# A change to a kernel

A Trainium2 kernel in raw Bass. Each change is traced through the code before it is run; then its result is given, and at the end why.

## The inputs

From the reference program:

~~~python
kernel_name = 'mk_xattn_ffn_d2_seqx_r8_a0d6be'
~~~

The reference program's inputs, by name, type and shape:

~~~text
x: float32 [32, 64, 256]
ctx_2048: float32 [32, 64, 256]
L0_xattn_W_q: float32 [64, 512]
L0_xattn_W_kv: float32 [64, 1024]
L0_xattn_W_out: float32 [512, 64]
L0_xattn_b_out: float32 [64]
L0_ffn_Wg: float32 [256, 8]
L0_ffn_W1: float32 [8, 256, 352]
L0_ffn_W3: float32 [8, 256, 352]
L0_ffn_W2: float32 [8, 352, 256]
L0_ffn_sw1: float32 [256, 352]
L0_ffn_sw3: float32 [256, 352]
L0_ffn_sw2: float32 [352, 256]
L1_xattn_wq: float32 [256, 2048]
L1_xattn_wk: float32 [256, 512]
L1_xattn_wv: float32 [256, 512]
L1_xattn_wo: float32 [2048, 256]
L1_xattn_wk_ctx: float32 [256, 512]
L1_xattn_wv_ctx: float32 [256, 512]
L1_xattn_q_norm_w: float32 [128]
L1_xattn_k_norm_w: float32 [128]
L1_ffn_gate_w: float32 [256, 8]
L1_ffn_w_gate: float32 [8, 256, 176]
L1_ffn_w_up: float32 [8, 256, 176]
L1_ffn_w_down: float32 [8, 176, 256]
~~~

## The kernel

This version passes the check below. Parts that the changes do not touch are left out, as marked.

~~~python
from contextlib import ExitStack
import numpy as np
import concourse.bass as bass
from concourse import mybir
F32 = mybir.dt.float32
F32R = mybir.dt.float32r
I32 = mybir.dt.int32
ALU = mybir.AluOpType
ACT = mybir.ActivationFunctionType
AX = mybir.AxisListType
P = 128
NB = 32
S = 64
D = 256
TILES = NB * S // P
# ... lines 16 to 32 left out
        if not any(sem is other for other in live):
            pool.sem_clear(sem)
def wait(eng, sem, value):
    if isinstance(value, int) and value <= 0:
        return
    eng.wait_ge(sem, value)
class Turns:
    def __init__(self, body, steps, lag, peeled=1):
        self.body, self.steps, self.lag, self.peeled = body, steps, lag, peeled
    def exists(self, i, j):
        return not isinstance(i, int) or 0 <= self.body * i + j < self.steps
    def at_most(self, value, limit):
        return min(value, limit) if isinstance(value, int) else value
    def run(self, eng, step):
        turns = self.steps // self.body
        for i in range(self.peeled):
            for j in range(self.body):
                step(i, j)
        with eng.Fori(self.peeled, turns - 1) as i:
            for j in range(self.body):
                step(i, j)
        for j in range(self.body):
            step(turns - 1, j)
        for j in range(self.lag):
            step(turns + j // self.body, j % self.body)
# ... lines 58 to 61 left out
def first_weights(nc, W_q, W_kv, W_out, b_out, x, x_all, stats, ident, score_w, out_w, bias0, gates, gates_loaded, load_ahead):
    scale = float(E0) ** -0.5
    with ExitStack() as ctx:
# ... lines 65 to 79 left out
        stored = s.sem("stored")
        with nc.Block() as block:
# ... lines 82 to 120 left out
            def _(dve):
# ... lines 122 to 130 left out
                for odd in range(2):
                    nc.vector.tensor_scalar(a_w[:, :, odd * E0:(odd + 1) * E0], ps_a[:, odd, 0:4, :], scale, None,
                                            ALU.mult).then_inc(stored, 1)
                dve.wait_ge(stored, 2)
                nc.vector.tensor_copy(score_w[:, :, 0, :], a_w[:]).then_inc(stored, 1)
                dve.wait_ge(stored, 3)
                nc.vector.tensor_tensor(score_w[:, :, 1, :], a_w[:], score_w[:, :, 0, :], ALU.subtract).then_inc(stored, 1)
                for odd in range(2):
                    r = slice(odd * E0, (odd + 1) * E0)
                    nc.vector.tensor_copy(out_w[r, :, :], ps_b[r, odd, 0:4, :]).then_inc(stored, 1)
# ... lines 141 to 173 left out
def first_attention(nc, ctx_in, ctx_tile, ctx_twice, ctx_loaded, x_all, stats, mean_var, rstd, ident, score_w, out_w, bias0, room, prefetch):
    with ExitStack() as ctx:
# ... lines 176 to 216 left out
        turn = Turns(BODY0, STEPS0, 7)
        exists = turn.exists
        def tile_of(i, j):
            return 2 * i + j // UNITS
        with nc.Block() as block:
# ... lines 222 to 229 left out
            def _(pool):
# ... lines 231 to 244 left out
                def step(i, j):
                    if exists(i, j):
                        normalise(i, j)
                    b = j % UNITS - CTX_AT
                    if b in (0, 1) and exists(i, j - b + UNITS - CTX_AT):
                        part_context(i, j - b + UNITS - CTX_AT, b)
# ... lines 251 to 254 left out
                turn.run(pool, step)
            @block.tensor
            def _(pe):
                def project(i, j):
# ... lines 259 to 261 left out
                    if (j - 3) % UNITS == 7:
                        wait(pe, ctxT_ready, turn.at_most(tile_of(i, j - 3) + 2, TILES))
# ... lines 264 to 314 left out
                def output(i, j):
# ... lines 316 to 318 left out
                    pe.wait_ge(q_ready, turn.at_most(2 * (BODY0 * i + j + 8), 2 * STEPS0))
# ... lines 320 to 325 left out
                def step(i, j):
                    if exists(i, j):
                        score(i, j)
                    if exists(i, j - 3):
                        turn_probs(i, j - 3)
                    if exists(i, j - 4):
                        values(i, j - 4)
                    if (j - 5) % UNITS == UNITS - 1 and exists(i, j - 5):
                        output(i, j - 5)
                    if j % UNITS == 6 and exists(i, j + UNITS):
                        turn_context(i, j + UNITS)
                    if exists(i, j + 3):
                        project(i, j + 3)
# ... lines 339 to 341 left out
                turn.run(pe, step)
            @block.scalar
            def _(act):
                def copy_context(i, j):
# ... lines 346 to 349 left out
                    nc.scalar.copy(ctx_T[:, j // UNITS % 2].rearrange("p k c -> p (k c)"), ps_q[:, 1, :]).then_inc(ctxT_ready, 1)
                def keep_x_high(i, j):
# ... lines 352 to 354 left out
                    for b in range(2):
                        r = slice(b * S, (b + 1) * S)
                        nc.scalar.copy(x_split[r, k, b, :], xn[r, k, :]).then_inc(x_high, 1)
                def keep_q_high(i, j):
# ... lines 359 to 361 left out
                    nc.scalar.copy(q_split[0:E0, j % 4, 0, :], ps_q[0:E0, 0, :]).then_inc(q_high_a, 1)
# ... lines 363 to 371 left out
                def copy_turned(i, j):
# ... lines 373 to 375 left out
                    nc.scalar.copy(probs_T[:, j % 2, 0], ps_pT[:, 0]).then_inc(turned_a, 1)
                def copy_heads(i, j):
# ... lines 378 to 380 left out
                    nc.scalar.copy(heads[j // UNITS % 2][:, b, j // 2 % 4, :], ps_o[:]).then_inc(heads_ready, 1)
                def step(i, j):
                    if j % UNITS == 7 and exists(i, j + UNITS):
                        copy_context(i, j + UNITS)
                    if exists(i, j + 2):
                        keep_q_high(i, j + 2)
                    if exists(i, j - 1):
                        exponents(i, j - 1)
                    if exists(i, j - 3):
                        copy_turned(i, j - 3)
                    if exists(i, j - 4):
                        copy_heads(i, j - 4)
                    if j % UNITS == 1 and exists(i, j + UNITS):
                        keep_x_high(i, j + UNITS)
# ... lines 395 to 398 left out
                turn.run(act, step)
            @block.vector
            def _(dve):
# ... lines 402 to 441 left out
                def update(i, j):
                    t = tile_of(i, j)
                    dve.wait_ge(out_done, t + 1)
                    dve.wait_ge(q_high_a, turn.at_most(BODY0 * i + j + 9, STEPS0))
# ... lines 446 to 451 left out
                def step(i, j):
                    if (j - 6) % UNITS == UNITS - 1 and exists(i, j - 6):
                        update(i, j - 6)
                    if exists(i, j + 2):
                        part_q(i, j + 2)
                    if (j - 7) % UNITS == UNITS - 1 and exists(i, j - 7):
                        take_stats(i, j - 7)
                    if exists(i, j):
                        maxima(i, j)
                    if exists(i, j - 1):
                        denominators(i, j - 1)
                    if exists(i, j - 3):
                        copy_turned(i, j - 3)
                    if j % UNITS == 0 and exists(i, j + UNITS):
                        normalise_rows(i, j + UNITS)
                    if j % UNITS == 2 and exists(i, j + UNITS):
                        part_rows(i, j + UNITS)
# ... lines 469 to 472 left out
                turn.run(dve, step)
E = 8
HID0 = 352
CHUNKS0 = [(0, 128), (128, 128), (256, 96)]
CAP = NB * S // E
SLOTS = E * CAP
FAR = 2 * SLOTS
def load_first_experts(eng, W1, W3, W2, w13, w2, loaded):
    for k in range(2):
        rows = slice(k * P, (k + 1) * P)
        for h, w in enumerate((W1, W3)):
            eng.dma_start(w13[:, k, :, h * HID0:(h + 1) * HID0],
                          w[:, rows, :].rearrange("e p h -> p e h")).then_inc(loaded, 16)
# ... lines 486 to 488 left out
def load_shared_expert(eng, sw1, sw3, sw2, s13, s2, loaded):
    for k in range(2):
        for h, w in enumerate((sw1, sw3)):
            eng.dma_start(s13[:, k, h * HID0:(h + 1) * HID0], w[k * P:(k + 1) * P, :]).then_inc(loaded, 16)
# ... lines 493 to 495 left out
def logits_stage(nc, label, x_all, mean_var, rstd, ident, gate_w, gates_loaded, logits, xn_all=None, loads=None):
    with ExitStack() as ctx:
        s = Scope(nc, ctx)
        rows = s.sb(f"rows_{label}", [P, 2, D])
        xT = s.sb(f"xT_{label}", [P, 2, D])
        ps_x = s.ps(f"ps_x_{label}", [P, 2, 512])
        ps_l = s.ps(f"ps_l_{label}", [P, 512])
        rows_ready = s.sem(f"rows_ready_{label}")
        kept = s.sem(f"kept_{label}")
        turned = s.sem(f"rows_turned_{label}")
        xT_ready = s.sem(f"xT_ready_{label}")
        logits_done = s.sem(f"logits_done_{label}")
        logits_kept = s.sem(f"logits_kept_{label}")
        turn = Turns(2, TILES, 1, 2)
        exists = turn.exists
        with nc.Block() as block:
# ... lines 512 to 514 left out
            def _(dve):
                def step(i, j):
                    if exists(i, j):
                        t = 2 * i + j
                        wait(dve, turned, t - 1)
                        nc.vector.tensor_scalar(rows[:, j, :], x_all[:, t, :], mean_var[:, t, 0:1],
                                                column(rstd, t), ALU.subtract, ALU.mult).then_inc(rows_ready, 1)
                        if xn_all is not None:
                            dve.wait_ge(rows_ready, t + 1)
                            nc.vector.tensor_copy(xn_all[:, t, :], rows[:, j, :]).then_inc(kept, 1)
                turn.run(dve, step)
# ... lines 526 to 528 left out
            def _(pe):
                if gates_loaded is not None:
                    pe.wait_ge(gates_loaded, 32)
                def step(i, j):
                    if exists(i, j):
                        t = 2 * i + j
                        pe.wait_ge(rows_ready, t + 1)
                        wait(pe, xT_ready, t - 1)
                        for k in range(2):
                            last = nc.tensor.transpose(ps_x[:, j, k * P:(k + 1) * P], rows[:, j, k * P:(k + 1) * P], ident[:])
                        last.then_inc(turned, 1)
                    if exists(i, j - 1):
                        t, m = 2 * i + j - 1, (j - 1) % 2
                        pe.wait_ge(xT_ready, t + 1)
                        for k in range(2):
                            last = nc.tensor.matmul(ps_l[:, E * t:E * t + E] if isinstance(t, int) else ps_l[:, bass.ds(E * t, E)],
                                                    xT[:, m, k * P:(k + 1) * P], gate_w[:, k, :],
                                                    start=(k == 0), stop=(k == 1))
                        last.then_inc(logits_done, 1)
                turn.run(pe, step)
            @block.scalar
            def _(act):
                def step(i, j):
                    if exists(i, j):
                        t = 2 * i + j
                        act.wait_ge(turned, t + 1)
                        wait(act, logits_done, t - 1)
                        nc.scalar.copy(xT[:, j, :], ps_x[:, j, 0:D]).then_inc(xT_ready, 1)
                turn.run(act, step)
# ... lines 558 to 574 left out
def first_routing(nc, logits, scatter_at, gather_at, gate, whole, parts, whole_loaded):
    with ExitStack() as ctx:
# ... lines 577 to 608 left out
        with nc.Block() as block:
# ... lines 610 to 614 left out
                               allow_small_or_imprecise_dtypes=True).then_inc(consts, 1)
                nc.gpsimd.memset(ones[:], 1.0).then_inc(made, 1)
                pool.wait_ge(made, 1)
                nc.gpsimd.affine_select(out=upto[:], in_=ones[:], compare_op=ALU.is_ge, fill=0.0, base=0,
                                        pattern=[[1, P]], channel_multiplier=-1).then_inc(consts, 1)
                for n, (w, h, r) in enumerate(pieces):
                    pool.wait_ge(high_made, n + 1)
                    nc.gpsimd.tensor_tensor(r, w, h, ALU.subtract).then_inc(low_made, 1)
            @block.vector
            def _(dve):
                link = Chain(dve, chain)
                dve.wait_ge(consts, 3)
                pick_first(link, nc, from_eight, logits, best, ranked, rank, one_hot)
                nc.vector.tensor_copy(one_hot_b[:], one_hot[:]).then_inc(hot_ready, 1)
                nc.vector.tensor_tensor(shifted[:], logits[:], wide(best[:]), ALU.subtract).then_inc(shift_ready, 1)
                dve.wait_ge(exp_done, 1)
                link(nc.vector.tensor_reduce(total[:], shifted[:], AX.X, ALU.add))
                link(nc.vector.reciprocal(gate[:], total[:]))
                dve.wait_ge(counted, 1)
                link(nc.vector.tensor_tensor(ranked[:], one_hot[:], ps_c[:, 0:TILES * E].rearrange("p (t e) -> p t e", e=E),
                                             ALU.mult))
                link(nc.vector.tensor_reduce(pos[:], ranked[:], AX.X, ALU.add))
                link(nc.vector.tensor_scalar(keep[:], pos[:], float(CAP), None, ALU.is_le))
                link(nc.vector.tensor_tensor(gate[:], gate[:], keep[:], ALU.mult))
                link(nc.vector.tensor_scalar(slot[:], rank[:], float(CAP), float(E * CAP - 1), ALU.mult, ALU.add))
                link(nc.vector.tensor_tensor(slot[:], slot[:], pos[:], ALU.add))
                link(nc.vector.tensor_tensor(idx[:, 0, :], slot[:], far[:], ALU.subtract))
                link(nc.vector.tensor_tensor(idx[:, 0, :], idx[:, 0, :], keep[:], ALU.mult))
                link(nc.vector.tensor_tensor(idx[:, 0, :], idx[:, 0, :], far[:], ALU.add))
                link(nc.vector.tensor_scalar(idx[:, 1, :], slot[:], float(-(SLOTS - 1)), None, ALU.add))
                link(nc.vector.tensor_tensor(idx[:, 1, :], idx[:, 1, :], keep[:], ALU.mult))
                link(nc.vector.tensor_scalar(idx[:, 1, :], idx[:, 1, :], float(SLOTS - 1), None, ALU.add))
                link(nc.vector.tensor_copy(scatter_at[:], idx[:, 0, :]))
                link(nc.vector.tensor_copy(gather_at[:], idx[:, 1, :]))
            @block.scalar
            def _(act):
                act.wait_ge(whole_loaded, SHARED_EXPERT_LOADED)
                for w, h, _ in pieces:
                    nc.scalar.copy(h, w).then_inc(high_made, 1)
                act.wait_ge(shift_ready, 1)
                nc.scalar.activation(shifted[:], shifted[:], ACT.Exp).then_inc(exp_done, 1)
            @block.tensor
            def _(pe):
                pe.wait_ge(hot_ready, 1)
                pe.wait_ge(consts, 3)
                hot = one_hot_b[:].rearrange("p t e -> p (t e)")
                last = nc.tensor.matmul(ps_c[:, 0:TILES * E], upto[:], hot, start=True, stop=False)
                for back in range(1, TILES):
                    last = nc.tensor.matmul(ps_c[:, back * E:TILES * E], ones[:], hot[:, 0:(TILES - back) * E],
                                            start=False, stop=(back == TILES - 1))
                last.then_inc(counted, 1)
def first_ffn(nc, label, ident, weights, weights_loaded=None, x_all=None, mean_var=None, rstd=None, table=None,
              results=None, loads=None, extra_pool=None, sems=None):
    split = table is None
    passes = ((0, 0), (0, 1), (1, 0)) if split else ((0, 0),)
    parts = ("high", "low") if split else ("whole",)
    dt = F32R if split else F32
    w13_of, w2_of = weights
    with ExitStack() as ctx:
        s = Scope(nc, ctx, sems)
        rows = s.sb(f"rows_{label}", [P, 2, D])
        xT = [s.sb(f"xT_{part}_{label}", [P, 2, D], dt) for part in parts]
        hid = s.sb(f"hid_{label}", [P, 2, HID0])
        hT = [s.sb(f"hT_{part}_{label}", [P, 2, 3, P], dt) for part in parts]
        y = s.sb(f"y_{label}", [P, 2, D])
        ps_x = s.ps(f"ps_x_{label}", [P, 512])
        ps_h = s.ps(f"ps_h_{label}", [P, 2, 2, 512])
        ps_hT = s.ps(f"ps_hT_{label}", [P, 512])
        ps_y = s.ps(f"ps_y_{label}", [P, 512])
        rows_ready = [s.sem(f"rows_ready{k}_{label}") for k in range(2)]
        rows_turned = s.sem(f"rows_turned_{label}")
        xT_ready = s.sem(f"xT_ready_{label}")
        xT_high = s.sem(f"xT_high_{label}") if split else None
        hT_high = s.sem(f"hT_high_{label}") if split else None
        h_done = s.sem(f"h_done_{label}")
        silu_ready = s.sem(f"silu_ready_{label}")
        hid_ready = s.sem(f"hid_ready_{label}")
        hid_turned = s.sem(f"hid_turned_{label}")
        hT_ready = s.sem(f"hT_ready_{label}")
        y_done = s.sem(f"y_done_{label}")
# ... lines 695 to 701 stand in the diff
            @block.sync
            def _(sp):
# ... lines 704 to 760 stand in the diff
                    if exists(i, j):
                        turn_rows(i, j)
                    if exists(i, j - 2):
                        turn_hidden(i, j - 2)
                    if exists(i, j - 1):
                        hidden(i, j - 1)
                    if exists(i, j - 2):
                        down(i, j - 2)
                if weights_loaded is not None:
                    pe.wait_ge(*weights_loaded)
                turn.run(pe, step)
            @block.scalar
# ... lines 773 to 792 stand in the diff
                                             ACT.Silu).then_inc(silu_ready, 1)
                turn.run(act, step)
# ... lines 795 to 811 stand in the diff
                def step(i, j):
                    if split and exists(i, j + 1):
                        stage_rows(i, j + 1)
                    if split and exists(i, j):
                        part_rows(i, j)
# ... lines 817 to 833 stand in the diff
def first_experts(nc, x_all, mean_var, rstd, ident, gate_w, gates_loaded, shared_weights, w13, w2, loaded, q_w, kv_w,
                  load_projections, table, results, table_zeroed,
                  gather_at, gate, sems, prefetch, live):
    with ExitStack() as ctx:
        s = Scope(nc, ctx, sems)
        xn_all = q_w[:].rearrange("p k n -> p (k n)").rearrange("p (t n) -> p t n", t=TILES)
        room = kv_w[:].rearrange("p w k n -> p (w k n)")
        s13 = room[:, 0:4 * HID0].rearrange("p (k n) -> p k n", k=2)
        s2 = room[:, 4 * HID0:4 * HID0 + 3 * D].rearrange("p (c n) -> p c n", c=3)
        shared_parts = [(s.sb(f"s13_{part}", [P, 2, 2 * HID0], F32R), s.sb(f"s2_{part}", [P, 3, D], F32R))
                        for part in ("high", "low")]
        logits = s.sb("logits_f", [P, TILES, E])
        scatter_at = s.sb("scatter_at", [P, TILES], I32)
        shared_loaded = s.sem("shared_loaded")
        scattered = s.sem("scattered")
        def loads(sp):
            load_shared_expert(sp, *shared_weights, s13, s2, shared_loaded)
            prefetch(sp)
        logits_stage(nc, "f", x_all, mean_var, rstd, ident, gate_w, gates_loaded, logits, xn_all, loads)
        first_routing(nc, logits, scatter_at, gather_at, gate, (s13, s2), shared_parts, shared_loaded)
        def scatter(pool):
            pool.wait_ge(table_zeroed, 16 * TILES)
            for t in range(TILES):
                nc.gpsimd.indirect_dma_start(out=table, out_offset=bass.IndirectOffsetOnAxis(ap=scatter_at[:, t:t + 1], axis=0),
                                             in_=xn_all[:, t, :], in_offset=None,
                                             bounds_check=SLOTS - 1, oob_is_err=False).then_inc(scattered, 16)
            pool.wait_ge(scattered, 16 * TILES)
        def load_next(sp):
            sp.wait_ge(scattered, 16 * TILES)
            load_projections(sp)
        first_ffn(nc, "shared", ident, (lambda e, k, w: shared_parts[w][0][:, k, :], lambda e, c, w: shared_parts[w][1][:, c, :]),
                  x_all=x_all, mean_var=mean_var, rstd=rstd, loads=load_next, extra_pool=scatter, sems=sems)
        before = len(SPENT)
        first_ffn(nc, "experts", ident, (lambda e, k, _: w13[:, k, e, :], lambda e, c, _: w2[:, c, e, :]),
                  (loaded, FIRST_EXPERTS_LOADED), table=table.rearrange("(n p) d -> n p d", p=P), results=results.rearrange("(n p) d -> n p d", p=P),
                  extra_pool=lambda pool: clear_spent(pool, before, (loaded, *live)), sems=sems)
H1 = 16
GROUPS = 4
DH = 128
HG = H1 // GROUPS
KEYS = 2 * S
BODY1 = 2 * GROUPS
STEPS1 = TILES * GROUPS
RMS_EPS = 1e-6
MASKED = -1e30
def load_second_projections(eng, wq, wk, wv, wk_ctx, wv_ctx, q_w, kv_w, loaded):
    eng.dma_start(q_w[:], wq.rearrange("(k p) n -> p k n", p=P)).then_inc(loaded, 16)
    for n, w in enumerate((wk_ctx, wk, wv_ctx, wv)):
        eng.dma_start(kv_w[:, n], w.rearrange("(k p) n -> p k n", p=P)).then_inc(loaded, 16)
def load_second_output(eng, wo, o_w, loaded):
    for n in range(2):
        eng.dma_start(o_w[:, 8 * n:8 * n + 8], wo[n * 1024:(n + 1) * 1024].rearrange("(h p) n -> p h n", p=P)).then_inc(loaded, 16)
SECOND_ATTENTION_LOADED = 16 * 7
def between_layers(nc, x_all, stats, mean_var, rstd, results, gather_at, gate, rope, q_norm, k_norm, tables, mask,
                   q_w, kv_w, loaded, q_parts, kv_parts, load_ahead, live):
    before = len(SPENT)
    with ExitStack() as ctx:
        s = Scope(nc, ctx)
        results_got = s.sb("results_got", [P, TILES, D])
        std = s.sb("std_c", [P, TILES])
        angle = s.sb("rope_angle", [P, 2, DH])
        w = s.sb("rope_w", [P, 2, DH])
        gathered = [s.sem(f"gathered{t}") for t in range(TILES)]
        added = s.sem("experts_added")
        stats_done = s.sem("stats_done_c")
        var_done = s.sem("var_done_c")
        eps_done = s.sem("eps_done_c")
        sqrt_done = s.sem("sqrt_done_c")
        angle_loaded = s.sem("angle_loaded")
        zeros = s.sem("mask_zero")
        steps = s.sem("rope_steps")
        masked = s.sem("mask_made")
        high_made = s.sem("weights_high")
        low_made = s.sem("weights_low")
        pieces = [[a[:, 1024 * n:1024 * (n + 1)] for a in group]
                  for group in ([a[:].rearrange("p k n -> p (k n)") for a in (q_w, *q_parts)],
                                [a[:].rearrange("p w k n -> p (w k n)") for a in (kv_w, *kv_parts)])
                  for n in range(4)]
        POOL_PIECES = (6, 7)
        def low(eng, n):
# ... lines 914 to 916 left out
        with nc.Block() as block:
# ... lines 918 to 925 left out
            def _(pool):
# ... lines 927 to 933 left out
                for t in range(TILES):
                    nc.gpsimd.indirect_dma_start(out=results_got[:, t, :], out_offset=None, in_=results,
# ... lines 936 to 943 left out
            def _(act):
                act.wait_ge(loaded, SECOND_ATTENTION_LOADED)
                for whole, high, _ in pieces:
                    nc.scalar.copy(high, whole).then_inc(high_made, 1)
# ... lines 948 to 984 left out
def second_attention(nc, ctx_in, rows, ctx_loaded, x_all, stats, mean_var, rstd, ident, q_parts, kv_parts, q_w, kv_w, o_w, tables, mask):
    with ExitStack() as ctx:
# ... lines 987 to 1011 left out
        ps_y = s.ps("a_ps_y", [P, 512])
        ps_x = s.ps("a_ps_x", [P, 512])
# ... lines 1014 to 1040 left out
        turn = Turns(BODY1, STEPS1, GROUPS + 3)
        exists = turn.exists
# ... lines 1043 to 1047 left out
        with nc.Block() as block:
            @block.sync
            def _(sp):
                with sp.Fori(1, TILES // 2) as i:
                    for k in range(2):
                        sp.wait_ge(rows_turned, 2 * i + k - 1)
                        sp.dma_start(rows[:, k, 1, :], src_tile[:, 2 * i + k, :]).then_inc(ctx_loaded[k], 16)
            @block.gpsimd
            def _(pool):
# ... lines 1057 to 1072 left out
                def step(i, j):
                    if exists(i, j - 4):
                        normalise(i, j - 4)
                    if exists(i, j) and not is_v(j):
                        for n in range(2):
                            rope(i, j, n)
                turn.run(pool, step)
            @block.tensor
            def _(pe):
                def turn_rows(i, j):
# ... lines 1083 to 1086 left out
                    for a in range(2):
                        for c in range(2):
                            last = nc.tensor.transpose(ps_x[:, (2 * a + c) * P:(2 * a + c + 1) * P],
                                                       rows[:, k, a, c * P:(c + 1) * P], ident[:])
# ... lines 1091 to 1148 left out
                def output(i, j):
# ... lines 1150 to 1153 left out
                    for h in range(HG):
                        last = nc.tensor.matmul(ps_y[:, 0:D], heads[:, j % 2, h].rearrange("p b s -> p (b s)"),
# ... lines 1156 to 1158 left out
                def step(i, j):
                    if exists(i, j - 4):
                        score(i, j - 4)
                    if exists(i, j - 5):
                        turn_probs(i, j - 5)
                    if exists(i, j):
                        project(i, j, 0)
                    if exists(i, j - 5):
                        values(i, j - 5)
                    if exists(i, j - 1) and not is_v(j - 1):
                        turn_rope(i, j - 1, 0)
                    if j % GROUPS == 3 and exists(i, j + 1):
                        turn_rows(i, j + 1)
                    if exists(i, j):
                        project(i, j, 1)
                    if exists(i, j - 5):
                        output(i, j - 5)
                    if exists(i, j - 1) and not is_v(j - 1):
                        turn_rope(i, j - 1, 1)
                pe.wait_ge(ident_cast, 1)
                turn_rows(0, 0)
                turn.run(pe, step)
            @block.scalar
            def _(act):
                def copy_rows(i, j):
# ... lines 1184 to 1186 left out
                    nc.scalar.copy(rowsT[0][:, k].rearrange("p a c n -> p (a c n)"), ps_x[:]).then_inc(rows_high, 1)
                def keep_values(i, j, n):
# ... lines 1189 to 1191 left out
                    for b in range(2):
                        nc.scalar.copy(v[n * S:(n + 1) * S, k, b, :], ps_p[n][b * S:(b + 1) * S, :]).then_inc(v_kept[n], 1)
# ... lines 1194 to 1206 left out
                def keep_rope(i, j, n):
                    k, r = j // GROUPS % 2, rope_steps(i, j)
                    act.wait_ge(rope_turned[n], r + 1)
                    if j % GROUPS == 0:
                        nc.scalar.copy(kT[:, k, :, :, n * S:(n + 1) * S],
                                       ps_r[:].rearrange("p (g b s) -> p b g s", g=GROUPS, b=2)).then_inc(rope_kept[n], 1)
                    else:
                        g = 2 * (j % GROUPS - 2) + n
                        nc.scalar.copy(qT[:, k, g].rearrange("p b h s -> p h b s"),
# ... lines 1216 to 1224 left out
                def keep_heads(i, j):
# ... lines 1226 to 1228 left out
                    nc.scalar.copy(heads[:, m].rearrange("p h b s -> p b h s"), ps_o[:]).then_inc(heads_ready, 1)
                def step(i, j):
                    if exists(i, j - 4):
                        exponents(i, j - 4)
                    rope = exists(i, j) and not is_v(j)
                    if rope:
                        squares(i, j, 0)
                    elif exists(i, j):
                        keep_values(i, j, 0)
                    if exists(i, j - 5):
                        keep_heads(i, j - 5)
                    if exists(i, j - 1) and not is_v(j - 1):
                        keep_rope(i, j - 1, 0)
                    if rope:
                        inverse(i, j, 0)
                    if j % GROUPS == 3 and exists(i, j + 1):
                        copy_rows(i, j + 1)
                    if rope:
                        squares(i, j, 1)
                    elif exists(i, j):
                        keep_values(i, j, 1)
                    if exists(i, j - 1) and not is_v(j - 1):
                        keep_rope(i, j - 1, 1)
                    if rope:
                        inverse(i, j, 1)
# ... lines 1254 to 1256 left out
                turn.run(act, step)
            @block.vector
            def _(dve):
                def normalise_rows(i, j):
                    t, k = 2 * i + j // GROUPS, j // GROUPS % 2
                    wait(dve, rows_turned, t - 1)
                    nc.vector.tensor_scalar(rows[:, k, 0, :], x_all[:, t, :], mean_var[:, t, 0:1], column(rstd, t),
                                            ALU.subtract, ALU.mult).then_inc(xn_ready, 1)
                def part_rows(i, j):
                    t, k = 2 * i + j // GROUPS, j // GROUPS % 2
                    dve.wait_ge(rows_high, t + 1)
                    nc.vector.tensor_tensor(rowsT[1][:, k].rearrange("p a c n -> p (a c n)"), ps_x[:],
                                            rowsT[0][:, k].rearrange("p a c n -> p (a c n)"), ALU.subtract).then_inc(rowsT_ready, 1)
                def rotate(i, j, n):
# ... lines 1271 to 1278 left out
                    def table(which, lo, hi):
                        return tables[:, row, which, lo:hi].unsqueeze(1).to_broadcast([P, HG, hi - lo])
                    nc.vector.tensor_tensor(turned_cos[:, n], job, table(0, 0, DH), ALU.mult)
                    nc.vector.tensor_tensor(turned_sin[:, n, :, 0:half], job[:, :, half:DH], table(1, 0, half), ALU.mult)
                    nc.vector.tensor_tensor(turned_sin[:, n, :, half:DH], job[:, :, 0:half], table(1, half, DH),
# ... lines 1284 to 1299 left out
                def update(i, j):
                    t = 2 * i + j // GROUPS
                    dve.wait_ge(out_done, BODY1 * i + j + 1)
                    nc.vector.tensor_tensor(x_all[:, t, :], x_all[:, t, :], ps_y[:, 0:D], ALU.add).then_inc(x_updated, 1)
# ... lines 1304 to 1307 left out
                def step(i, j):
                    if exists(i, j - 4):
                        maxima(i, j - 4)
                    if exists(i, j - 5):
                        copy_probs(i, j - 5)
                    if exists(i, j - 4):
                        denominators(i, j - 4)
                    if exists(i, j) and not is_v(j):
                        rotate(i, j, 0)
                    if j % GROUPS == 2 and exists(i, j + 2):
                        normalise_rows(i, j + 2)
                    if j % GROUPS == 3 and exists(i, j + 1):
                        part_rows(i, j + 1)
                    if exists(i, j) and not is_v(j):
                        rotate(i, j, 1)
                    if (j - 5) % GROUPS == GROUPS - 1 and exists(i, j - 5):
                        update(i, j - 5)
                    if (j - 6) % GROUPS == GROUPS - 1 and exists(i, j - 6):
                        take_stats(i, j - 6)
                normalise_rows(0, 0)
                part_rows(0, 0)
                turn.run(dve, step)
# ... lines 1330 to 1346 left out
def second_routing(nc, logits, combine, w_gu, gu_parts, gu_loaded, high_made, low_made):
    with ExitStack() as ctx:
# ... lines 1349 to 1363 left out
        with nc.Block() as block:
# ... lines 1365 to 1386 left out
            def _(act):
                act.wait_ge(gu_loaded, 64)
                def high(experts):
                    for e in experts:
                        for k in range(2):
                            nc.scalar.copy(gu_parts[0][:, k, e, :], w_gu[k][:, e, :]).then_inc(high_made, 1)
# ... lines 1393 to 1396 left out
def second_ffn(nc, x_all, mean_var, rstd, ident, w_gu, gu_parts, high_made, low_made, w_d, d_loaded, combine, out):
    with ExitStack() as ctx:
        s = Scope(nc, ctx)
        rows = s.sb("e_rows", [P, 2, D])
        xT = [s.sb(f"e_xT_{n}", [P, 2, 2, P], F32R) for n in ("high", "low")]
        act_g = s.sb("e_act_g", [P, 4, HID1])
        hid = s.sb("e_hid", [P, 2, E * HID1])
        hT = [s.sb(f"e_hT_{n}", [P, 2, BLOCKS1, P], F32R) for n in ("high", "low")]
# ... lines 1405 to 1407 left out
        ps_x = s.ps("e_ps_x", [P, 512])
        ps_y = s.ps("e_ps_y", [P, 512])
        rows_ready = s.sem("e_rows_ready")
        rows_turned = s.sem("e_rows_turned")
        xT_high = s.sem("e_xT_high")
        xT_ready = s.sem("e_xT_ready")
# ... lines 1414 to 1417 left out
        hT_high = s.sem("e_hT_high")
# ... lines 1419 to 1423 left out
        stored = s.sem("e_stored")
        turn = Turns(BODY2, TILES * E, E + 4)
        exists = turn.exists
# ... lines 1427 to 1433 left out
        with nc.Block() as block:
            @block.sync
            def _(sp):
                for t in range(TILES):
                    sp.wait_ge(x_ready, t + 1)
                    sp.dma_start(out_tile[:, t, :], x_all[:, t, :]).then_inc(stored, 16)
                sp.wait_ge(stored, 16 * TILES)
# ... lines 1441 to 1448 left out
            def _(pe):
                def turn_rows(i, j):
                    t, k = tile_of(i, j), j // E % 2
                    pe.wait_ge(rows_ready, t + 1)
                    wait(pe, xT_ready, t)
                    for c in range(2):
                        last = nc.tensor.transpose(ps_x[:, c * P:(c + 1) * P], rows[:, k, c * P:(c + 1) * P], ident[:])
                    last.then_inc(rows_turned, 1)
                def hidden(i, j):
                    u, k = BODY2 * i + j, j // E
                    pe.wait_ge(xT_ready, tile_of(i, j) + 1)
# ... lines 1460 to 1463 left out
                    for m, (c, r, w) in enumerate(products):
                        last = nc.tensor.matmul(ps_h[j % 4][:, 0:2 * HID1], xT[r][:, k, c, :], gu_parts[w][:, c, j % E, :],
# ... lines 1466 to 1477 left out
                def down(i, j):
# ... lines 1479 to 1484 left out
                    for n, (m, r, w) in enumerate(products):
                        last = nc.tensor.matmul(ps_y[:, 0:D], hT[r][:, k, m, :], d_parts[w][:, m, :],
                                                start=(n == 0), stop=(n == len(products) - 1))
                    last.then_inc(y_done, 1)
                def step(i, j):
                    if exists(i, j):
                        hidden(i, j)
                    if j % E == 4 and exists(i, j + 4):
                        turn_rows(i, j + 4)
                    for n, j0 in groups_due(j):
                        if exists(i, j0):
                            turn_group(i, j0, n)
                    if (j - down_at) % E == 0 and exists(i, j - down_at):
                        down(i, j - down_at)
                turn_rows(0, 0)
                turn.run(pe, step)
            @block.scalar
            def _(act):
                def copy_rows(i, j):
# ... lines 1504 to 1506 left out
                    nc.scalar.copy(xT[0][:, k].rearrange("p c n -> p (c n)"), ps_x[:, 0:D]).then_inc(xT_high, 1)
# ... lines 1508 to 1512 left out
                def copy_group(i, j, n):
# ... lines 1514 to 1517 left out
                    nc.scalar.copy(hT[0][:, k, lo:hi, :], ps_t[(3 * (j // E) + n) % 2][:, 0:hi - lo, :]).then_inc(hT_high, 1)
                def step(i, j):
                    if j % E == 4 and exists(i, j + 4):
                        copy_rows(i, j + 4)
                    if exists(i, j):
                        silu(i, j)
                    for n, j0 in groups_due(j):
                        if exists(i, j0):
                            copy_group(i, j0, n)
                copy_rows(0, 0)
                act.wait_ge(d_loaded, 16)
                for lo, hi in GROUP_BLOCKS:
                    nc.scalar.copy(d_parts[0][:, lo:hi, :], w_d[:, lo:hi, :]).then_inc(d_high, 1)
                turn.run(act, step)
            @block.vector
            def _(dve):
                def stage_rows(i, j):
                    t = tile_of(i, j)
                    wait(dve, rows_turned, t - 1)
                    nc.vector.tensor_scalar(rows[:, j // E % 2, :], x_all[:, t, :], mean_var[:, t, 0:1], column(rstd, t),
                                            ALU.subtract, ALU.mult).then_inc(rows_ready, 1)
                def part_rows(i, j):
                    t, k = tile_of(i, j), j // E % 2
                    dve.wait_ge(xT_high, t + 1)
                    nc.vector.tensor_tensor(xT[1][:, k].rearrange("p c n -> p (c n)"), ps_x[:, 0:D],
                                            xT[0][:, k].rearrange("p c n -> p (c n)"), ALU.subtract).then_inc(xT_ready, 1)
# ... lines 1544 to 1551 left out
                def part_group(i, j, n):
                    t, k = tile_of(i, j), j // E % 2
                    lo, hi = GROUP_BLOCKS[n]
                    dve.wait_ge(hT_high, 3 * t + n + 1)
                    nc.vector.tensor_tensor(hT[1][:, k, lo:hi, :], ps_t[(3 * (j // E) + n) % 2][:, 0:hi - lo, :],
                                            hT[0][:, k, lo:hi, :], ALU.subtract).then_inc(hT_ready, 1)
                def update(i, j):
                    t = tile_of(i, j)
                    dve.wait_ge(y_done, t + 1)
                    nc.vector.tensor_tensor(x_all[:, t, :], x_all[:, t, :], ps_y[:, 0:D], ALU.add).then_inc(x_ready, 1)
                def step(i, j):
                    if exists(i, j):
                        gated(i, j)
                    if j % E == 2 and exists(i, j + 6):
                        stage_rows(i, j + 6)
                    if j % E == 5 and exists(i, j + 3):
                        part_rows(i, j + 3)
                    for n, j0 in groups_due(j):
                        if exists(i, j0):
                            part_group(i, j0, n)
                    if (j - down_at) % E == 0 and exists(i, j - down_at):
                        update(i, j - down_at)
                stage_rows(0, 0)
                part_rows(0, 0)
                turn.run(dve, step)
# ... lines 1577 to 1587 left out
def build(nc, a, out):
    SPENT.clear()
    table = nc.dram_tensor("expert_rows", [SLOTS, D], F32, kind="Internal").ap()
    results = nc.dram_tensor("expert_results", [SLOTS, D], F32, kind="Internal").ap()
    with ExitStack() as ctx:
# ... lines 1593 to 1610 left out
        with ExitStack() as first:
            f = Scope(nc, first)
            w13 = f.sb("w13", [P, 2, E, 2 * HID0])
# ... lines 1614 to 1616 left out
            with ExitStack() as attention:
# ... lines 1618 to 1637 left out
                def prefetch_experts(sp):
                    load_first_experts(sp, a["L0_ffn_W1"], a["L0_ffn_W3"], a["L0_ffn_W2"], w13, w2, first_loaded)
                    sp.wait_ge(zero_made, 1)
                    for n in range(TILES):
                        sp.dma_start(table[n * P:(n + 1) * P, :], zero[:]).then_inc(table_zeroed, 16)
# ... lines 1643 to 1646 left out
            first_experts(nc, x_all, mean_var, rstd, ident, gates[0], gates_loaded,
                          (a["L0_ffn_sw1"], a["L0_ffn_sw3"], a["L0_ffn_sw2"]), w13, w2, first_loaded,
                          q_w, kv_w, load_projections,
                          table, results, table_zeroed, gather_at, gate, late,
                          lambda sp: load_second_output(sp, a["L1_xattn_wo"], o_w, second_loaded),
                          (second_loaded,))
        with ExitStack() as attention:
# ... lines 1654 to 1658 left out
            rows = t.sb("a_rows", [P, 2, 2, D])
            ctx_loaded = [t.sem(f"a_ctx_loaded{k}") for k in range(2)]
            def load_second_context(sp):
                for k in range(2):
                    sp.dma_start(rows[:, k, 1, :], a["ctx_2048"].rearrange("(t b) d n -> (b d) t n", b=2)[:, k, :]
                                 ).then_inc(ctx_loaded[k], 16)
            between_layers(nc, x_all, stats, mean_var, rstd, results, gather_at, gate, a["rope"], a["L1_xattn_q_norm_w"],
# ... lines 1666 to 1668 left out
            second_attention(nc, a["ctx_2048"], rows, ctx_loaded, x_all, stats, mean_var, rstd, ident, q_parts, kv_parts,
# ... lines 1670 to 1684 left out
def kernel(**inputs):
# ... lines 1686 to 1695 left out
    return r.results[0]["out"]
~~~

## The check

Each version is built for the chip and then run in the instruction-level simulator with its race detector on. The run must end, and the outputs must be finite and agree with the reference within bounds. A version can fail by a data race, a semaphore race, a deadlock, NaN or inf, wrong values, a read of memory that it has not written, or a refusal by the build. The simulator fills memory that was never written with NaN and refuses most reads of bytes that still belong to an earlier tile.

## Change 1, to the kernel above

~~~diff
--- before.py
+++ after.py
@@ -695,7 +695,7 @@
         y_used = s.sem(f"y_used_{label}")
         stored = [s.sem(f"stored{k}_{label}") for k in range(2)]
         each = 16 if table is not None else 1
-        turn = Turns(2, TILES, 4, 2)
+        turn = Turns(4, TILES, 4)
         exists = turn.exists
         with nc.Block() as block:
             block.gpsimd(extra_pool)
@@ -704,57 +704,50 @@
                 if table is None:
                     loads(sp)
                     return
-                def step(i, j):
-                    if exists(i, j):
-                        n = 2 * i + j
+                for n in range(TILES + 3):
+                    if n < TILES:
                         wait(sp, rows_turned, n - 1)
-                        sp.dma_start(rows[:, j, :], table[n]).then_inc(rows_ready[j], 16)
-                    if exists(i, j - 3):
-                        n = 2 * i + j - 3
-                        sp.wait_ge(y_used, n + 1)
-                        sp.dma_start(results[n], y[:, (j - 3) % 2, :]).then_inc(stored[(j - 3) % 2], 16)
-                for j in range(2):
-                    step(0, j)
-                for i in range(1, TILES // 2 + 2):
-                    for j in range(2):
-                        step(i, j)
+                        sp.dma_start(rows[:, n % 2, :], table[n]).then_inc(rows_ready[n % 2], 16)
+                    if n >= 3:
+                        sp.wait_ge(y_used, n - 2)
+                        sp.dma_start(results[n - 3], y[:, (n - 3) % 2, :]).then_inc(stored[(n - 3) % 2], 16)
                 for k in range(2):
                     sp.wait_ge(stored[k], 16 * TILES // 2)
             @block.tensor
             def _(pe):
                 def turn_rows(i, j):
-                    n = 2 * i + j
-                    pe.wait_ge(rows_ready[j % 2], each * (i + 1))
+                    n = 4 * i + j
+                    pe.wait_ge(rows_ready[j % 2], each * (2 * i + j // 2 + 1))
                     wait(pe, xT_ready, n)
                     for k in range(2):
                         last = nc.tensor.transpose(ps_x[:, k * P:(k + 1) * P], rows[:, j % 2, k * P:(k + 1) * P], ident[:])
                     last.then_inc(rows_turned, 1)
                 def hidden(i, j):
-                    n, m = 2 * i + j, j % 2
+                    n, m = 4 * i + j, j % 2
                     pe.wait_ge(xT_ready, n + 1)
                     wait(pe, hid_ready, n - 1)
                     products = [(k, *p) for k in range(2) for p in passes]
                     for h in range(2):
                         for q, (k, r, w) in enumerate(products):
                             last = nc.tensor.matmul(ps_h[:, m, h, 0:HID0], xT[r][:, m, k * P:(k + 1) * P],
-                                                    w13_of(i + j // 2, k, w)[:, h * HID0:(h + 1) * HID0],
+                                                    w13_of(2 * i + j // 2, k, w)[:, h * HID0:(h + 1) * HID0],
                                                     start=(q == 0), stop=(q == len(products) - 1))
                     last.then_inc(h_done, 1)
                 def turn_hidden(i, j):
-                    n, m = 2 * i + j, j % 2
+                    n, m = 4 * i + j, j % 2
                     pe.wait_ge(hid_ready, n + 1)
                     wait(pe, hT_ready, n)
                     for c, (r0, w) in enumerate(CHUNKS0):
                         last = nc.tensor.transpose(ps_hT[0:w, c * P:(c + 1) * P], hid[:, m, r0:r0 + w], ident[:])
                     last.then_inc(hid_turned, 1)
                 def down(i, j):
-                    n, m = 2 * i + j, j % 2
+                    n, m = 4 * i + j, j % 2
                     pe.wait_ge(hT_ready, n + 1)
                     wait(pe, y_used, n)
                     products = [(c, *p) for c in range(3) for p in passes]
                     for q, (c, r, w) in enumerate(products):
                         n_rows = CHUNKS0[c][1]
-                        last = nc.tensor.matmul(ps_y[:, 0:D], hT[r][0:n_rows, m, c, :], w2_of(i + j // 2, c, w)[0:n_rows, :],
+                        last = nc.tensor.matmul(ps_y[:, 0:D], hT[r][0:n_rows, m, c, :], w2_of(2 * i + j // 2, c, w)[0:n_rows, :],
                                                 start=(q == 0), stop=(q == len(products) - 1))
                     last.then_inc(y_done, 1)
                 def step(i, j):
@@ -773,20 +766,20 @@
             def _(act):
                 def step(i, j):
                     if exists(i, j):
-                        n = 2 * i + j
+                        n = 4 * i + j
                         act.wait_ge(rows_turned, n + 1)
                         wait(act, h_done, n - 1)
-                        nc.scalar.copy(xT[0][:, j, :], ps_x[:, 0:D]).then_inc(xT_high if split else xT_ready, 1)
+                        nc.scalar.copy(xT[0][:, j % 2, :], ps_x[:, 0:D]).then_inc(xT_high if split else xT_ready, 1)
                     if exists(i, j - 2):
-                        n = 2 * i + j - 2
+                        n = 4 * i + j - 2
                         act.wait_ge(hid_turned, n + 1)
                         wait(act, y_done, n - 1)
                         w = CHUNKS0[2][1]
-                        nc.scalar.copy(hT[0][0:w, j, 2, :], ps_hT[0:w, 2 * P:3 * P])
-                        nc.scalar.copy(hT[0][:, j, 0:2, :], ps_hT[:, 0:2 * P].rearrange("p (c n) -> p c n", c=2)
+                        nc.scalar.copy(hT[0][0:w, j % 2, 2, :], ps_hT[0:w, 2 * P:3 * P])
+                        nc.scalar.copy(hT[0][:, j % 2, 0:2, :], ps_hT[:, 0:2 * P].rearrange("p (c n) -> p c n", c=2)
                                        ).then_inc(hT_high if split else hT_ready, 1)
                     if exists(i, j - 1):
-                        n = 2 * i + j - 1
+                        n = 4 * i + j - 1
                         act.wait_ge(h_done, n + 1)
                         wait(act, hid_turned, n - 1)
                         nc.scalar.activation(hid[:, (j - 1) % 2, :], ps_h[:, (j - 1) % 2, 0, 0:HID0],
@@ -795,17 +788,17 @@
             @block.vector
             def _(dve):
                 def stage_rows(i, j):
-                    n = 2 * i + j
+                    n = 4 * i + j
                     wait(dve, rows_turned, n - 1)
                     nc.vector.tensor_scalar(rows[:, j % 2, :], x_all[:, n, :], mean_var[:, n, 0:1], column(rstd, n),
                                             ALU.subtract, ALU.mult).then_inc(rows_ready[j % 2], 1)
                 def part_rows(i, j):
-                    dve.wait_ge(xT_high, 2 * i + j + 1)
+                    dve.wait_ge(xT_high, 4 * i + j + 1)
                     nc.vector.tensor_tensor(xT[1][:, j % 2, :], ps_x[:, 0:D], xT[0][:, j % 2, :],
                                             ALU.subtract).then_inc(xT_ready, 1)
                 def part_hidden(i, j):
                     w, m = CHUNKS0[2][1], j % 2
-                    dve.wait_ge(hT_high, 2 * i + j + 1)
+                    dve.wait_ge(hT_high, 4 * i + j + 1)
                     nc.vector.tensor_tensor(hT[1][0:w, m, 2, :], ps_hT[0:w, 2 * P:3 * P], hT[0][0:w, m, 2, :], ALU.subtract)
                     nc.vector.tensor_tensor(hT[1][:, m, 0:2, :], ps_hT[:, 0:2 * P].rearrange("p (c n) -> p c n", c=2),
                                             hT[0][:, m, 0:2, :], ALU.subtract).then_inc(hT_ready, 1)
@@ -817,17 +810,17 @@
                     if split and exists(i, j - 2):
                         part_hidden(i, j - 2)
                     if exists(i, j - 1):
-                        n, m = 2 * i + j - 1, (j - 1) % 2
+                        n, m = 4 * i + j - 1, (j - 1) % 2
                         dve.wait_ge(silu_ready, n + 1)
                         nc.vector.tensor_tensor(hid[:, m, :], hid[:, m, :], ps_h[:, m, 1, 0:HID0], ALU.mult).then_inc(hid_ready, 1)
                     if exists(i, j - 2):
-                        n = 2 * i + j - 2
+                        n = 4 * i + j - 2
                         dve.wait_ge(y_done, n + 1)
                         if table is None:
                             nc.vector.tensor_tensor(x_all[:, n, :], x_all[:, n, :], ps_y[:, 0:D], ALU.add).then_inc(y_used, 1)
                         else:
-                            wait(dve, stored[j], 16 * (i - 1))
-                            nc.vector.tensor_copy(y[:, j, :], ps_y[:, 0:D]).then_inc(y_used, 1)
+                            wait(dve, stored[j % 2], 16 * (2 * i + (j - 2) // 2))
+                            nc.vector.tensor_copy(y[:, j % 2, :], ps_y[:, 0:D]).then_inc(y_used, 1)
                 if split:
                     stage_rows(0, 0)
                 turn.run(dve, step)
~~~

### Trace

1. The diff, hunk by hunk.
 - Hunk 1: `turn = Turns(2, TILES, 4, 2)` becomes `Turns(4, TILES, 4)`. The body has four tiles, one turn is peeled and the lag stays 4. This is used by both calls of `first_ffn` ("shared" and "experts").
 - Hunk 2, sync: the i/j loop becomes a flat `for n in range(TILES + 3)`. It touches `rows`, `rows_ready`, `y`, `stored`, `table` and `results`.
 - Hunk 2, tensor: n becomes 4i+j, the `rows_ready` count becomes `each * (2 * i + j // 2 + 1)`, and the expert index becomes `2 * i + j // 2`.
 - Hunk 3, scalar: n becomes 4i+j; the slots of `xT[0]` and `hT[0]` become `j % 2`.
 - Hunk 4, vector staging: n becomes 4i+j in `stage_rows`, `part_rows` and `part_hidden`.
 - Hunk 5, vector tail: n becomes 4i+j, the slot of `y` and `stored` becomes `j % 2`, and the stored count becomes `16 * (2 * i + (j - 2) // 2)`.
 No tile, bank or semaphore is added or resized.

2. Trip count. TILES = 32*64//128 = 16, so turns = 16//4 = 4. `run` does i=0 with j 0..3 as plain integers, `eng.Fori(1, 3)`, then i=3, then the lag as (4,0)..(4,3). The old form peeled 0 and 1, looped `Fori(2, 7)` and then ran 7, so the end must be exclusive for it to cover eight turns once. The new loop therefore runs i = 1, 2. Tiles are 0–3, 4–7, 8–11 and 12–15: each once.

3. Does a symbolic i let a tile through that does not exist? `exists` returns True for any non-integer i. The lowest reference is `exists(i, j - 2)` at i=1, j=0, which is tile 2. The highest is `stage_rows(i, j + 1)` at i=2, j=3, which is tile 12. Both are real. At i=0, `exists(0, -2)` and `exists(0, -1)` are False. At i=3, j=3, `exists(3, 4)` gives 16 < 16, False. In the lag, (4,0) does hidden for 15 and down for 14, (4,1) does down for 15, and (4,2), (4,3) are empty. The tail drains.

4. Sync queue. For n < 16, `wait(sp, rows_turned, n - 1)` requires tile n-2 to have left slot n % 2 before the load. At n=2 the value is 1; at n=15 it is 14. Stores run for n = 3..18, tile n-3 = 0..15, with `y_used >= n - 2`, which is tile+1. The old loop gave load n, then store n-3, up to i=9. The sequence of DMAs is identical, and each `stored[k]` gets 8 increments of 16, meeting the final `16 * TILES // 2` = 128.

5. Two DMAs on one semaphore? The Trainium skill's DMA page warns that two transfers in flight on one semaphore can fill each other's count. For `rows_ready[k]`, the load of tile n needs tile n-2 transposed, and `turn_rows` of n-2 had waited for the full count of that load. Only one is in flight per semaphore. For `stored[k]`, tile n's store needs `y_used`, and the vector engine waits for the slot's previous store first. That depends on step 6.

6. The stored count. The copy of tile n into y slot n % 2 needs n//2 earlier stores of that slot. New: n = 4i+j-2, count 2i + (j-2)//2 with floor division.
 - i=0: j=2 gives tile 0, value 0, skipped; j=3 gives tile 1, (1)//2 = 0, skipped.
 - i=1: j=0 gives tile 2, 2-1 = 1, value 16; j=1 gives tile 3, (-1)//2 = -1, value 16; j=2 gives tile 4, value 32; j=3 gives tile 5, value 32.
 - i=4: j=0 gives tile 14, value 16*7 = 112.
 Each equals 16*(n//2). The parity of n is the parity of j because 4i-2 is even, so `y[:, j % 2, :]` and `stored[j % 2]` match the sync side's `(n - 3) % 2` for the same tile. The question closes on that line.

7. Is `rows_ready` off after regrouping? Slot j % 2 at tile 4i+j needs n//2+1 fills. Tile 0: 1; tile 3: 1+1 = 2; tile 4 (i=1, j=0): 3; tile 15 (i=3, j=3): 6+1+1 = 8. With `each` 16 the last wait is 128, all eight loads; with `each` 1 it is 8, the number of `stage_rows` for that slot. `stage_rows` is called with j+1 up to 4, where `rows_ready[4 % 2]` is slot 0 and n = 4i+4: consistent.

8. Expert index. CAP = 2048//8 = 256, so each expert owns two tiles and tile n needs expert n//2. `hidden(i, j - 1)` at j=0 gets -1: 2i-1, tile 4i-1, right. At j=1 and 2 it is 2i, at j=3 it gets 2: 2i+1, tile 4i+2, right. `down(i, j - 2)` gets -2 and -1: 2i-1 for tiles 4i-2 and 4i-1; 0 and 1: 2i. In the lag, i=4: hidden(4,-1) takes expert 7 and both downs take 7. No index reaches 8. The "shared" lambdas ignore e.

9. Slots between engines.
 - xT: scalar writes `j % 2` for tile 4i+j; `hidden` reads m = (j-1) % 2 for tile 4i+j-1, with -1 % 2 = 1. Parities agree.
 - hid: written at `(j - 1) % 2`, read by `turn_hidden` at (j-2) % 2 one step later for the same tile.
 - hT: written at `j % 2` for tile 4i+j-2; `down` reads (j-2) % 2, equal.
 The old scalar index `j` would have been 2 or 3 in a two-slot tile; both copies of hT and the xT copy now use `j % 2`.

10. PSUM `ps_x`, `ps_hT` and `ps_y` have one buffer each. Transpose of tile n waits `xT_ready >= n`; in the split form `xT_ready` comes from vector `part_rows`, which waits `xT_high >= n+1` first, so scalar read, vector read and the next transpose are ordered. `turn_hidden` waits `hT_ready >= n`, with `hT_high` ordering scalar before vector. `down` waits `y_used >= n`. `ps_h` has two halves by m, each [2,512] fp32, so two banks per slot; `hidden` of n waits `hid_ready >= n - 1`, tile n-2 consumed. All these counts were re-based to 4i+j, and none keeps 2i.

11. Could the order deadlock? Per engine, the steps now appear as tiles 0,1,2,…,17 exactly as before, since 4i+j enumerates what 2i+j did. In the first loop trip, tensor at i=1, j=0 waits `rows_ready[0]` for fill 3 (tile 4), whose writer needs `rows_turned >= 3`, that is tile 2, done in the peeled turn. Vector there stages tile 5 after `rows_turned >= 4`, tile 3. Tensor then turns hidden 2 after `hid_ready >= 3`, which vector gave at step 3. No cycle.

12. Is the generated code legal? Semaphore values and indices are affine in i, as in `logits_stage`, where `x_all[:, t, :]` has t = 2i+j. Expert operands at 2i plus a constant keep partitions in dim 0 and unit inner steps. The body holds four tiles of register-addressed matmul operands instead of two, for experts 16 in hidden and 12 in down. How the builder allocates registers for them is not visible; other loops here unroll eight or more steps with symbolic waits.

13. Weighing. The riskiest altered access is the overwrite of `y`, closed by `wait(dve, stored[j % 2], 16 * (2 * i + (j - 2) // 2))`, equal to 16*(n//2) on every trip. No fault was met; register pressure in the longer body is the only remaining doubt. The forecast is that the version behaves as the same pipeline with a different unrolling and passes.

Verdict before the run: it passes the check (chance of passing: 92 in 100).

### Result

The version passed the check.

## Why change 1 passed

A near version failed with a data race:

~~~text
RaceCondition: Single-core race (core 0)
WRITE(y_experts) without proper synchronization with prior op READ(y_experts) that updates stored0_experts to 112, but this WRITE only waited on stored0_experts >= 96. The prior op is SDMA packets on HWDGE queue of SP (qSPDynamicHW) engines 0,1,2,3,4,5,6,7,8,9,10,11,12,13,14,15 (#124 on engine 0).
Prior Instruction I-5490 :  SP DMACopy wait:S[y_used_experts]>=13 out=[dt.float32@expert_results_set+393216:[[256, 128], [1, 256]]] in=[dt.float32@y_experts_set:[[512, 128], [1, 256]]] queue=qSPDynamicHW mode=Copy oob_is_err=True cce_op=AluOpType.bypass single_packet=False ant_dge_precooked=True  update:S[stored0_experts]+=16
[cut]
~~~

From that version to this one:

~~~diff
--- before.py
+++ after.py
@@ -820,5 +820,5 @@
                             nc.vector.tensor_tensor(x_all[:, n, :], x_all[:, n, :], ps_y[:, 0:D], ALU.add).then_inc(y_used, 1)
                         else:
-                            wait(dve, stored[j % 2], 16 * (2 * i + (j - 2) // 2 - 1))
+                            wait(dve, stored[j % 2], 16 * (2 * i + (j - 2) // 2))
                             nc.vector.tensor_copy(y[:, j % 2, :], ps_y[:, 0:D]).then_inc(y_used, 1)
                 if split:
~~~

The easiest place to break was the reuse of the two-slot `y`. In the "experts" call the vector engine copies tile n into slot n % 2, and the sync queue stores it by DMA. Before that copy, the n//2 earlier stores from the slot must have landed, which is a count of 16*(n//2).

With n = 4i+j-2, `wait(dve, stored[j % 2], 16 * (2 * i + (j - 2) // 2))` gives exactly that: 16 at i=1, j=0 (tile 2) and 112 at i=4, j=0 (tile 14).

The near version kept an extra `- 1`, which gives 96 for tile 14. Its message reports that pair. The unordered read is the SP DMACopy that waits `y_used_experts` >= 13 and stores tile 12 (393216 = 12 × 128 × 256). That store takes `stored0_experts` to 112, but the write waited only for 96.

The rule comes from the message and the code: an overwrite must be ordered after the DMA that reads the slot, and a wait for the count that the reading DMA itself produces does that. The DMA page supports it, since only the full increment of 16 shows that a transfer is complete. The other slots, expert indices and counts follow from 4i+j, and each matches its partner.

On a chip. No chip run of this version is shown, and a pass in the simulator leaves that open.

The trace in hindsight. Step 6 decided it: it recounted the stored wait per trip and reached 112 for tile 14, the number in the near version's message.

One side remark is false. Step 11 says "the steps now appear as tiles 0,1,2,…,17". With a lag of 4, `run` visits 4i+j = 0 to 19, while tiles are only 0 to 15, as step 3 had it. Its point that the order is unchanged still holds, because the old form also visited 0 to 19.

The other counts recompute as written: 8 fills per slot, tile 12 as the loop's highest tile, and 16 and 12 register-addressed expert operands.

Step 12 left register allocation open as a doubt about the builder; the pass settles it for this build.

To carry over. When a loop over a two-slot buffer whose slots are stored by DMA, each slot with its own semaphore, is regrouped from two tiles per turn to four, recompute each reuse wait on those semaphores as 16 times the number of earlier stores from that slot, on a middle trip and in the lag. One count too low can let the overwrite pass the DMA that still reads the slot.
